# A change to a kernel

A Trainium2 kernel in Tile. Each change is traced through the code before it is run; then its result is given, and at the end why.

## The kernel

This version passes the check below.

~~~python
import math
from itertools import chain
import concourse.bass as bass
import concourse.tile as tile
from concourse import mybir, bass_isa
from concourse.masks import make_identity
F32 = mybir.dt.float32
F16 = mybir.dt.float16
BF16 = mybir.dt.bfloat16
I32 = mybir.dt.int32
AF = mybir.ActivationFunctionType
ALU = mybir.AluOpType
AX = mybir.AxisListType
PSUM = bass.MemoryType.PSUM
P = 128
D = 256
S = 1024
NT = S // P
H = 16
HD = 64
NPAIR = H // 2
E = 8
HID = 128
MH = 512
EPS = 1e-5
CX = 4.0
CQK = 8.0
AQK = CX * CQK
CV = 8.0
AV = CX * CV
CWO = 32.0
CW1 = 32.0
CG = 16.0
CW2 = 32.0
SEXP = 1.0 / (16.0 * AQK * AQK)
CM = 1024.0
LOGP = math.log(1024.0)
FILL = 0.85
JOBS = (0.75,)
GP = 4
BLD = 2
BU = 2
BH = 1
BAT = 3
PR = (0, 0, 0)
XP = 1
AP_ = 1
BWO = 1
PLO = 8
HACT = (0, 0, 1)
NPT = 3
BPT = 2
BPK = 4
LT = 1
LV = 5
class Job:
    def __init__(self, prep, comp):
        self.prep, self.comp, self.done = prep, comp, False
class Kernel:
    def __init__(self, tc, a, nb):
        self.tc, self.nc, self.a, self.nb = tc, tc.nc, a, nb
        self.n = 0
        self.fill, self.owed = [], 0.0
        self.jobs, self.job, self.job_owed = [], None, 0.0
    def tile(self, pool, shape, dt, tag, **kw):
        self.n += 1
        return pool.tile(shape, dt, tag=tag, name=f"{tag}_{self.n}", **kw)
    def S_(self):
        return self.tile(self.psS, [P, 1024], F32, "S")
    def C_(self):
        return self.tile(self.psC, [P, 512], F32, "C")
    def F_(self):
        return self.tile(self.psF, [P, 512], F32, "F")
    def run(self):
        tc = self.tc
        with tc.tile_pool(name="const", bufs=1) as self.cp, \
             tc.tile_pool(name="main", bufs=1) as self.mp, \
             tc.tile_pool(name="dram", bufs=1, space=bass.MemoryType.DRAM) as self.dp, \
             tc.tile_pool(name="psS", bufs=2, space=PSUM) as self.psS, \
             tc.tile_pool(name="psA", bufs=1, space=PSUM) as self.psA, \
             tc.tile_pool(name="psF", bufs=2, space=PSUM) as self.psF, \
             tc.tile_pool(name="psC", bufs=1, space=PSUM) as self.psC:
            self.x1d = [self.tile(self.dp, [S, D], F32, f"x1d{b}") for b in range(self.nb)]
            self.gd = self.tile(self.dp, [2 * self.nb, E, S], F32, "gd")
            self.av = self.psA.tile([P, 4, P], F32, tag="av", name="av")
            self.xa, self.h, self.ln1, self.late = {}, {}, {}, []
            with tc.tile_pool(name="setup", bufs=3) as self.sp:
                x0 = {i: self.load_x(0, i) for i in range(2)}
                self.setup_ffn()
                first, rest = self.front(0, x0), self.setup_attention()
                self.jobs += first
                while not first[-1].done:
                    self.job_step()
                self.finish(rest)
                self.add_bo()
            with tc.tile_pool(name="att", bufs=1) as self.ap:
                self.attention()
                self.drain()
                self.finish_jobs(self.jobs[:])
    def push(self, rank, g):
        at = len(self.fill)
        while at and self.fill[at - 1][0] > rank:
            at -= 1
        self.fill.insert(at, (rank, g))
        return g
    def pump(self, budget, job_budget):
        self.owed += budget
        while self.owed > 0 and self.fill:
            self.step()
        self.owed = min(self.owed, 1.0)
        self.job_owed += job_budget
        while self.job_owed > 0 and (self.job or self.jobs):
            self.job_step()
        self.job_owed = min(self.job_owed, 1.0)
    def step(self):
        item = self.fill[0]
        c = next(item[1], None)
        if c is None:
            self.fill.remove(item)
        else:
            self.owed -= c
    def job_step(self):
        if self.job is None:
            self.job = self.jobs.pop(0)
            for _ in self.job.prep:
                pass
        c = next(self.job.comp, None)
        if c is None:
            self.job.done, self.job = True, None
        else:
            self.job_owed -= c
            if self.jobs:
                next(self.jobs[0].prep, None)
    def drain(self, g=None):
        while self.fill and (g is None or any(x[1] is g for x in self.fill)):
            self.step()
    def finish_jobs(self, jobs):
        while not all(j.done for j in jobs):
            self.job_step()
    def finish(self, g):
        for _ in g:
            pass
    def split_w(self, src, scale, col, name, width):
        nc = self.nc
        C = src.shape[1]
        if name is None:
            hi = self.tile(self.sp, [P, C, width], F16, "sph", bufs=2)
            lo = self.tile(self.sp, [P, C, width], F16, "spl", bufs=2)
        else:
            hi = self.cp.tile([P, C, width], F16, tag=name + "h", name=name + "h")
            lo = self.cp.tile([P, C, width], F16, tag=name + "l", name=name + "l")
        def go():
            for c in range(C):
                if col is not None:
                    nc.vector.tensor_scalar(src[:, c, :], src[:, c, :], col[:, c:c + 1], scale, ALU.mult, ALU.mult)
                    nc.scalar.copy(hi[:, c, :], src[:, c, :])
                    nc.vector.tensor_tensor(lo[:, c, :], src[:, c, :], hi[:, c, :], ALU.subtract)
                else:
                    nc.scalar.mul(hi[:, c, :], src[:, c, :], scale)
                    nc.vector.scalar_tensor_tensor(lo[:, c, :], src[:, c, :], scale, hi[:, c, :],
                                                   ALU.mult, ALU.subtract)
                yield 0
        return hi, lo, go()
    def split_to(self, src, scale, col, dram, at):
        C, width = src.shape[1:]
        hi, lo, g = self.split_w(src, scale, col, None, width)
        yield from g
        for i, t in enumerate((hi, lo)):
            self.nc.sync.dma_start(dram[i, :, at:at + C * width].rearrange("p (c n) -> p c n", c=C), t[:])
    def split_now(self, *args):
        hi, lo, g = self.split_w(*args)
        for _ in g:
            pass
        return hi, lo
    def cols(self, ap, n, name):
        t = self.cp.tile([P, n], F32, tag=name, name=name)
        self.nc.sync.dma_start(t[:], ap.rearrange("(c p) -> p c", p=P), allow_slow_non_contiguous=True)
        return t
    def load_w(self, ap, c, width):
        t = self.tile(self.sp, [P, c, width], F32, "wload")
        self.nc.sync.dma_start(t[:], ap.rearrange("(c p) n -> p c n", p=P))
        return t
    def bias_cols(self, w, bcol, scale, base, name):
        nc = self.nc
        n = base.shape[1]
        out = self.cp.tile([P, n], F32, tag=name, name=name)
        ps = self.av[:, 0, :]
        for i in range(n):
            for kc in range(2):
                nc.tensor.matmul(ps[:, i:i + 1], w[:, kc, i * P:(i + 1) * P], bcol[:, kc:kc + 1],
                                 start=(kc == 0), stop=(kc == 1))
        nc.vector.tensor_tensor(out[:], ps[:, :n], base[:], ALU.add)
        nc.vector.tensor_scalar(out[:], out[:], scale, None, ALU.mult)
        return out
    def row_bcast(self, ap, n, name):
        t = self.cp.tile([P, n], F32, tag=name, name=name)
        self.nc.sync.dma_start(t[:], ap.rearrange("(o n) -> o n", o=1).broadcast_to([P, n]))
        return t
    def setup_ffn(self):
        nc, a, cp = self.nc, self.a, self.cp
        self.ident = cp.tile([P, P], F32, tag="ident", name="ident")
        make_identity(nc, self.ident[:])
        gw = self.tile(self.sp, [P, 2, E], F32, "gwl", bufs=1)
        nc.sync.dma_start(gw[:], a["gW"].rearrange("(c p) n -> p c n", p=P))
        self.rs = self.row_bcast(a["rs"], 1, "rs")
        wf = self.tile(self.sp, [P, E + 1, 512], F32, "wf", bufs=1)
        for kc in range(2):
            nc.sync.dma_start(wf[:, :E, kc * HID:(kc + 1) * HID],
                              a["W1f"][:, kc * P:(kc + 1) * P, :].rearrange("e p h -> p e h"))
            nc.sync.dma_start(wf[:, E, kc * HID:(kc + 1) * HID], a["Ws1"][kc * P:(kc + 1) * P, :])
        self.b1 = cp.tile([P, E + 1], F32, tag="b1f", name="b1f")
        nc.sync.dma_start(self.b1[:, :E], a["b1f"].rearrange("e p -> p e"), allow_slow_non_contiguous=True)
        nc.sync.dma_start(self.b1[:, E:], a["bs1"].rearrange("(p o) -> p o", o=1), allow_slow_non_contiguous=True)
        nc.sync.dma_start(wf[:, :E, 2 * HID:], a["W2f"].rearrange("e p n -> p e n"))
        nc.sync.dma_start(wf[:, E, 2 * HID:], a["Ws2"])
        b2 = self.tile(self.sp, [E + 1, 1, D], F32, "b2f", bufs=1)
        nc.sync.dma_start(b2[:E, 0, :], a["b2f"])
        nc.sync.dma_start(b2[E:E + 1, 0, :], a["bs2"].rearrange("(o n) -> o n", o=1))
        self.gw = self.split_now(gw, CW1, None, "gw", E)
        self.wfs = cp.tile([P, E + 1, 2, 512], F16, tag="wfs", name="wfs")
        for e in range(E + 1):
            nc.scalar.mul(self.wfs[:, e, 0, :], wf[:, e, :], CW1)
            nc.vector.scalar_tensor_tensor(self.wfs[:, e, 1, :], wf[:, e, :], CW1, self.wfs[:, e, 0, :],
                                           ALU.mult, ALU.subtract)
        self.b2h = cp.tile([E + 1, D], F16, tag="b2h", name="b2h")
        self.b2l = cp.tile([E + 1, D], F16, tag="b2l", name="b2l")
        nc.scalar.mul(self.b2h[:], b2[:, 0, :], CW2)
        nc.vector.scalar_tensor_tensor(self.b2l[:], b2[:, 0, :], CW2, self.b2h[:], ALU.mult, ALU.subtract)
        self.rank = cp.tile([P, NT, E], F32, tag="rank", name="rank")
        nc.gpsimd.iota(self.rank[:], [[0, NT], [-1, E]], base=E, channel_multiplier=0,
                       allow_small_or_imprecise_dtypes=True)
        self.gth = cp.tile([E + 1, S], F16, tag="gth", name="gth")
        self.gtl = cp.tile([E + 1, S], F16, tag="gtl", name="gtl")
        nc.gpsimd.memset(self.gth[:], CG)
        nc.gpsimd.memset(self.gtl[:], 0.0)
    def setup_attention(self):
        nc, a, cp = self.nc, self.a, self.cp
        self.mk = cp.tile([1, 2, P], F16, tag="mk", name="mk")
        nc.gpsimd.memset(self.mk[:], 0.0)
        nc.gpsimd.memset(self.mk[:, 0, P - 1:P], -999.0)
        nc.gpsimd.memset(self.mk[:, 1, 0:1], 1.0 / SEXP)
        self.V = []
        for i in range(2):
            t = cp.tile([P, NT, 2, 129], F16, tag=f"V{i}", name=f"V{i}")
            nc.gpsimd.memset(t[:, :, :, 64:65], 1.0)
            self.V.append(t)
        yield 0
        self.wqd = self.tile(self.dp, [NPAIR, P, 3, 2, 2, P], F16, "wqd")
        self.bqkv = []
        for i, n in enumerate("qkv"):
            s = self.cols(a[f"ln{n}_s"], 2, f"ln{n}s")
            bc = self.cols(a[f"ln{n}_b"], 2, f"ln{n}b")
            base = self.cols(a[f"b{n}"], NPAIR, f"b{n}base")
            w = self.load_w(a[f"W{n}"], 2, H * HD)
            bias = self.bias_cols(w, bc, AQK if i < 2 else AV, base, f"bias{n}")
            yield 0
            hi, lo, g = self.split_w(w, CQK if i < 2 else CV, s, None, H * HD)
            yield from g
            for l, t in enumerate((hi, lo)):
                for kc in range(2):
                    nc.sync.dma_start(self.wqd[:, :, i, l, kc].rearrange("c p n -> p c n"),
                                      t[:, kc].rearrange("p (c n) -> p c n", c=NPAIR))
            self.bqkv.append(bias)
        self.wod = self.tile(self.dp, [2, P, 8 * D], F16, "wod")
        w = self.load_w(a["Wo"], 8, D)
        self.bo = self.row_bcast(a["bo"], D, "bo")
        bv = self.tile(self.sp, [P, NPAIR, P], F32, "bvb", bufs=1)
        nc.vector.tensor_copy(bv[:], self.bqkv[2][:].unsqueeze(2).to_broadcast([P, NPAIR, P]))
        ps = self.av[:, 2:4, :].rearrange("p a b -> p (a b)")
        for c in range(NPAIR):
            nc.tensor.matmul(ps, bv[:, c, :], w[:, c, :], start=(c == 0), stop=(c == NPAIR - 1))
        nc.vector.scalar_tensor_tensor(self.bo[:], ps, 1.0 / AV, self.bo[:], ALU.mult, ALU.add)
        yield from self.split_to(w, CWO, None, self.wod, 0)
        s = self.cols(a["lnm_s"], 2, "lnms")
        bc = self.cols(a["lnm_b"], 2, "lnmb")
        base = self.cols(a["b1"], 4, "b1base")
        w = self.load_w(a["W1"], 2, MH)
        self.mb1 = self.bias_cols(w, bc, 1.0, base, "mb1")
        hi, lo, g = self.split_w(w, CW1, s, "mw1", MH)
        yield from g
        self.mw1 = hi, lo
        w = self.load_w(a["W2"], 4, D)
        hi, lo, g = self.split_w(w, CW2, None, "mw2", D)
        yield from g
        self.mw2 = hi, lo
        self.mb2 = self.row_bcast(a["b2"], D, "mb2")
    def stats(self, x, mv, r, twice=False):
        nc = self.nc
        for t in range(4):
            st = self.tile(self.mp, [P, 6], F32, "bst", bufs=2)
            nc.vector.bn_stats(st[:], x[:, t, :])
            nc.vector.bn_aggr(mv[:, t, :], st[:])
            if t % 2:
                yield 0
        k = 2 if twice else 1
        v = self.tile(self.mp, [P, 4, 2], F32, "var", bufs=2)[:, :, :k]
        nc.vector.tensor_scalar(v[:, :, 0], mv[:, :, 1], EPS, None, ALU.add)
        if twice:
            nc.vector.scalar_tensor_tensor(v[:, :, 1], v[:, :, 0], EPS, mv[:, :, 1], ALU.mult, ALU.add)
        o = r[:, :, :k]
        u = self.tile(self.mp, [P, 4, 2], F32, "rsq", bufs=2)[:, :, :k]
        nc.vector.tensor_scalar(o.bitcast(I32), v.bitcast(I32), 1, None, ALU.logical_shift_right)
        nc.vector.tensor_scalar(o.bitcast(I32), o.bitcast(I32), -1, 0x5f3759df, ALU.mult, ALU.add)
        for _ in range(3):
            nc.vector.tensor_tensor(u, o, o, ALU.mult)
            nc.vector.scalar_tensor_tensor(u, u, -0.5, v, ALU.mult, ALU.mult)
            nc.vector.scalar_tensor_tensor(o, u, 1.5, o, ALU.add, ALU.mult)
        nc.vector.tensor_scalar(o[:, :, k - 1], o[:, :, k - 1], CX, None, ALU.mult)
        yield 0
    def ln_tiles(self, name, bufs=2):
        return (self.tile(self.mp, [P, 4, 2], F32, name + "mv", bufs=bufs),
                self.tile(self.mp, [P, 4, 2], F32, name + "r", bufs=bufs))
    def transposed(self, x, mv, r, xt, dma):
        nc = self.nc
        for g in range(0, 4, 2):
            xn = self.tile(self.mp, [P, 2, D], F32, "ld", bufs=BLD)
            for t in range(2):
                i = g + t
                nc.vector.tensor_scalar(xn[:, t, :], x[:, i, :], mv[:, i, 0:1], r[:, i:i + 1],
                                        ALU.subtract, ALU.mult)
            if dma:
                st = self.tile(self.mp, [P, 2, 2, D], F16, "xs", bufs=2)
                nc.scalar.copy(st[:, :, 0], xn[:])
                (nc.gpsimd if XP else nc.vector).tensor_tensor(st[:, :, 1], xn[:], st[:, :, 0], ALU.subtract)
                nc.sync.dma_start_transpose(xt[:, g:g + 2].rearrange("p t i c -> p (t i) c"),
                                            st[:].rearrange("p t i c -> p (t i c)"))
            else:
                ps = self.F_()
                pv = ps[:].rearrange("p (t k c) -> p t k c", t=2, k=2)
                for t in range(2):
                    for kc in range(2):
                        nc.tensor.transpose(pv[:, t, kc, :], xn[:, t, kc * P:(kc + 1) * P], self.ident[:])
                nc.scalar.copy(xt[:, g:g + 2, 0:2, :], pv)
                nc.vector.tensor_tensor(xt[:, g:g + 2, 2:4, :], pv, xt[:, g:g + 2, 0:2, :], ALU.subtract)
            yield 0
    def half_tile(self):
        return self.tile(self.mp, [P, 4, 4, P], F16, "xF", bufs=2)
    def mm3(self, out, wh, wl, xh, xl, first=True, last=True):
        mm = self.nc.tensor.matmul
        mm(out, wh, xh, start=first, stop=False)
        mm(out, wh, xl, start=False, stop=False)
        mm(out, wl, xh, start=False, stop=last)
    def router(self, xt, slot, half):
        nc, wk = self.nc, self.mp
        gh, gl = self.gw
        n = 4
        ps = self.F_()
        for t in range(n):
            o = ps[:, t * E:(t + 1) * E]
            for kc in range(2):
                self.mm3(o, xt[:, t, kc, :], xt[:, t, 2 + kc, :], gh[:, kc, :], gl[:, kc, :],
                         first=(kc == 0), last=(kc == 1))
        def new(tag):
            return self.tile(wk, [P, n, E], F32, tag)[:]
        def new1(tag):
            return self.tile(wk, [P, n], F32, tag)[:]
        rank = self.rank[:, :n]
        sc = new("sc")
        nc.scalar.activation(sc, ps[:, :n * E].rearrange("p (t e) -> p t e", e=E), AF.Exp, scale=-1.0 / (CX * CW1))
        nc.vector.tensor_scalar(sc, sc, 1.0, None, ALU.add)
        nc.vector.reciprocal(sc, sc)
        nc.vector.tensor_scalar(sc, sc, self.rs[:], None, ALU.mult)
        yield 0
        tops, ones = [], []
        cur = sc
        for i in range(2):
            m = new1(f"top{i}")
            nc.vector.tensor_reduce(m, cur, AX.X, ALU.max)
            eq = new("eq")
            nc.vector.tensor_tensor(eq, cur, m.unsqueeze(2).to_broadcast([P, n, E]), ALU.is_equal)
            nc.vector.tensor_tensor(eq, eq, rank, ALU.mult)
            f = new1("first")
            nc.vector.tensor_reduce(f, eq, AX.X, ALU.max)
            oh = new(f"oh{i}")
            nc.vector.tensor_tensor(oh, rank, f.unsqueeze(2).to_broadcast([P, n, E]), ALU.is_equal)
            tops.append(m)
            ones.append(oh)
            if i == 0:
                nxt = new("sc2")
                nc.vector.scalar_tensor_tensor(nxt, oh, -1e30, sc, ALU.mult, ALU.add)
                cur = nxt
            yield 0
        den = new1("den")
        nc.vector.tensor_tensor(den, tops[0], tops[1], ALU.add)
        nc.vector.reciprocal(den, den)
        nc.vector.tensor_scalar(den, den, CG, None, ALU.mult)
        g = new("gates")
        for i in range(2):
            nc.vector.tensor_tensor(tops[i], tops[i], den, ALU.mult)
            nc.vector.tensor_tensor(ones[i], ones[i], tops[i].unsqueeze(2).to_broadcast([P, n, E]), ALU.mult)
        nc.vector.tensor_tensor(g, ones[0], ones[1], ALU.add)
        yield 0
        gt = self.tile(wk, [E, 512], F32, "ld", bufs=BLD)
        ps = self.F_()
        for t in range(4):
            nc.tensor.transpose(ps[:E, t * P:(t + 1) * P], g[:, t, :], self.ident[:])
        o = slice(half * 512, half * 512 + 512)
        nc.scalar.copy(gt[:], ps[:E, :])
        nc.sync.dma_start(self.gd[slot, :, o], gt[:])
        nc.scalar.copy(self.gth[:E, o], gt[:])
        nc.vector.tensor_tensor(self.gtl[:E, o], gt[:], self.gth[:E, o], ALU.subtract)
        yield 0
    def ffn(self, x, slot, half, burst, before=None, after=None):
        nc, wk = self.nc, self.mp
        mm = nc.tensor.matmul
        xt = None
        def prep():
            nonlocal xt
            mv, r = self.ln_tiles("f")
            yield from self.stats(x(), mv, r)
            xt = self.half_tile()
            yield from self.transposed(x(), mv, r[:, :, 0], xt, not burst)
            yield from self.router(xt, slot, half)
        def first(q, out):
            qs = slice(half * 512 + q * 256, half * 512 + q * 256 + 256)
            u = self.tile(wk, [P, E + 1, 256], F32, "u", bufs=BU)
            ts = slice(q * 2, q * 2 + 2)
            for es in ((0, 1, 2, 3), (4, 5, 6, 7), (8,)) if burst else ((0, 1), (2, 3), (4, 5), (6, 7), (8,)):
                ps = self.S_() if burst else self.F_()
                for i, e in enumerate(es):
                    o = ps[:, i * 256:i * 256 + 256]
                    for kc in range(2):
                        ks = slice(kc * HID, (kc + 1) * HID)
                        self.mm3(o.rearrange("p (t c) -> p t c", t=2), self.wfs[:, e, 0, ks], self.wfs[:, e, 1, ks],
                                 xt[:, ts, kc, :], xt[:, ts, 2 + kc, :], first=(kc == 0), last=(kc == 1))
                    nc.scalar.activation(u[:, e, :], o, AF.Gelu if burst else AF.Identity, bias=self.b1[:, e:e + 1],
                                         scale=1.0 / (CX * CW1))
                yield 0.65 * len(es)
            if not burst:
                nc.scalar.activation(u[:], u[:], AF.Gelu)
            hp = self.tile(wk, [P, 2, E + 1, 256], F16, "hp", bufs=BH)
            for g in range(4):
                es = slice(g * 2, g * 2 + 2)
                gb = self.tile(wk, [P, 2, 256], F32, "gb", bufs=2)
                nc.sync.dma_start(gb[:], self.gd[slot, es, qs].unsqueeze(0).broadcast_to([P, 2, 256]))
                (nc.gpsimd if g < GP else nc.vector).tensor_tensor(u[:, es], u[:, es], gb[:], ALU.mult)
                nc.scalar.copy(hp[:, 0, es], u[:, es])
                nc.vector.tensor_tensor(hp[:, 1, es], u[:, es], hp[:, 0, es], ALU.subtract)
                yield 0
            nc.scalar.mul(hp[:, 0, E], u[:, E], CG)
            nc.vector.scalar_tensor_tensor(hp[:, 1, E], u[:, E], CG, hp[:, 0, E], ALU.mult, ALU.subtract)
            out.append(hp)
            yield 0
        def second(q, hp):
            acc = self.C_()
            for e in range(E + 1):
                wh, wl = self.wfs[:, e, 0, 256:], self.wfs[:, e, 1, 256:]
                for t in range(2):
                    ts = slice(t * P, (t + 1) * P)
                    o = acc[:, t * D:(t + 1) * D]
                    mm(o, hp[:, 0, e, ts], wh, start=(e == 0 and t == 0), stop=False, skip_group_check=True)
                    mm(o, hp[:, 0, e, ts], wl, start=False, stop=False, skip_group_check=True)
                    mm(o, hp[:, 1, e, ts], wh, start=False, stop=False, skip_group_check=True)
                    if e == E:
                        tg = slice(half * 512 + q * 256 + t * P, half * 512 + q * 256 + (t + 1) * P)
                        mm(o, self.gth[:, tg], self.b2h[:], start=False, stop=False, skip_group_check=True)
                        mm(o, self.gth[:, tg], self.b2l[:], start=False, stop=False, skip_group_check=True)
                        mm(o, self.gtl[:, tg], self.b2h[:], start=False, stop=True, skip_group_check=True)
                yield 0.65
            xs = x()[:, q * 2:q * 2 + 2, :].rearrange("p t d -> p (t d)")
            nc.vector.scalar_tensor_tensor(xs, acc[:], 0.5 / (CG * CW2), xs, ALU.mult, ALU.add)
        def comp():
            hid = []
            yield from first(0, hid)
            yield from first(1, hid)
            yield from second(0, hid[0])
            yield from second(1, hid[1])
            yield from after()
        return Job(prep(), comp())
    def half_of(self, a, half):
        return a[half * 512:half * 512 + 512].rearrange("(t p) d -> p t d", p=P)
    def load_x(self, b, half):
        x = self.tile(self.mp, [P, 4, D], F32, "x", bufs=2)
        self.nc.sync.dma_start(x[:], self.half_of(self.a["x"][b], half))
        return x
    def front(self, b, xs=None):
        nc = self.nc
        self.ln1[b] = []
        xs = xs or {}
        def job(half):
            def x():
                if half not in xs:
                    xs[half] = self.load_x(b, half)
                return xs[half]
            def after():
                nc.sync.dma_start(self.half_of(self.x1d[b], half), x()[:])
                ln = self.ln_tiles("a", 6)
                self.ln1[b].append(ln)
                yield from self.stats(x(), *ln, True)
                if b == 0:
                    yield from self.front_ln(b, half, x())
            return self.ffn(x, 2 * b, half, b == 0, after=after)
        return [job(0), job(1)]
    def front_ln(self, b, half, x=None):
        nc, mp = self.nc, self.mp
        if half == 0:
            self.h[b] = self.tile(mp, [P, NT, D], F32, "h", bufs=2)
            self.xa[b] = self.tile(mp, [P, NT, 4, P], F16, "xA")
        hs = slice(half * 4, half * 4 + 4)
        h, xa = self.h[b][:, hs], self.xa[b][:, hs]
        if x is None:
            x = h
            nc.sync.dma_start(h, self.half_of(self.x1d[b], half))
        mv, r = self.ln1[b][half]
        yield from self.transposed(x, mv, r[:, :, 1], xa, b > 0)
        for t in range(4):
            nc.vector.tensor_scalar(h[:, t, :], x[:, t, :], mv[:, t, 0:1], r[:, t, 0:1], ALU.subtract, ALU.mult)
        self.late.append(h)
        if b:
            self.add_bo()
        yield 0
    def add_bo(self):
        for h in self.late:
            self.nc.gpsimd.tensor_tensor(h, h, self.bo[:].unsqueeze(1).to_broadcast([P, 4, D]), ALU.add)
        self.late = []
    def project_qk(self, b, p):
        nc = self.nc
        xa = self.xa[b]
        w = self.tile(self.mp, [P, 3, 2, 2, P], F16, "wq", bufs=2)
        nc.sync.dma_start(w[:], self.wqd[p])
        self.wq[b, p] = w
        st = self.staged[b, p] = []
        for i in range(2):
            wh, wl, bias = w[:, i, 0], w[:, i, 1], self.bqkv[i]
            hi = self.tile(self.ap, [P, S], F16, "qk"[i] + "hi", bufs=2 - i)
            lo = self.tile(self.ap, [P, S], F16, "qk"[i] + "lo", bufs=1 + i)
            for g in range(2):
                o = slice(g * 512, g * 512 + 512)
                ps = self.F_()
                for kc in range(2):
                    self.mm3(ps[:].rearrange("p (t c) -> p t c", t=4), wh[:, kc], wl[:, kc],
                             xa[:, g * 4:g * 4 + 4, kc, :], xa[:, g * 4:g * 4 + 4, 2 + kc, :],
                             first=(kc == 0), last=(kc == 1))
                nc.scalar.activation(hi[:, o], ps[:], AF.Identity, bias=bias[:, p:p + 1], scale=1.0)
                nc.vector.scalar_tensor_tensor(lo[:, o], ps[:], bias[:, p:p + 1], hi[:, o], ALU.add, ALU.subtract)
                yield 1.3
            st += [hi, lo]
    def stack(self, b, p, j):
        dma = self.nc.sync.dma_start
        qh, ql, kh, kl = self.staged[b, p]
        r = slice(j * 64, j * 64 + 64)
        A = self.tile(self.ap, [P, S], F16, "A", bufs=2)
        C = self.tile(self.ap, [P, S], F16, "C", bufs=2)
        dma(A[0:64, :], qh[r, :])
        dma(A[64:128, :], ql[r, :])
        dma(C[0:64, :], kh[r, :])
        dma(C[64:128, :], kh[r, :])
        self.stacks[b, p, j] = A, C, qh[r, :], kl[r, :]
    def project_v(self, b, p):
        nc = self.nc
        xa = self.xa[b]
        V = self.V[(b * NPAIR + p) % 2]
        w = self.wq.pop((b, p))
        wh, wl = w[:, 2, 0], w[:, 2, 1]
        for g in range(2):
            ps = self.F_()
            for t in range(4):
                for kc in range(2):
                    self.mm3(ps[:, t * P:(t + 1) * P], xa[:, g * 4 + t, kc, :], xa[:, g * 4 + t, 2 + kc, :], wh[:, kc], wl[:, kc],
                             first=(kc == 0), last=(kc == 1))
            src = ps[:].rearrange("p (t j d) -> p t j d", t=4, j=2)
            vs = V[:, g * 4:g * 4 + 4]
            nc.scalar.copy(vs[:, :, :, 0:64], src)
            nc.vector.tensor_tensor(vs[:, :, :, 65:129], src, vs[:, :, :, 0:64], ALU.subtract)
            yield 1.4
    def att_transposed(self, b, p, att):
        nc = self.nc
        st = self.tile(self.ap, [P, 2, S], F16, "pk", bufs=BPK)
        av = att[:].rearrange("p t d -> p (t d)")
        nc.scalar.copy(st[:, 0], av)
        (nc.gpsimd if AP_ else nc.vector).tensor_tensor(st[:, 1], av, st[:, 0], ALU.subtract)
        aT = self.tile(self.ap, [P, 2, S], F16, "aT", bufs=BAT)
        nc.sync.dma_start_transpose(aT[:].rearrange("p i (t c) -> p (i t) c", c=P), st[:].rearrange("p i k -> p (i k)"))
        self.aT[b, p] = aT[:, 0], aT[:, 1]
        yield 0.3
    def scores(self, i):
        nc, ap = self.nc, self.ap
        mm = nc.tensor.matmul
        b, p, j, t = self.chunks[i]
        A, C, qh, kl = self.stacks[b, p, j]
        qs = slice(t * P, (t + 1) * P)
        ps = self.S_()
        for h in range(2):
            mm(ps[:, h * 512:h * 512 + 512], A[:, qs], C[:, h * 512:h * 512 + 512], start=True, stop=False,
               skip_group_check=True)
        if t == 0:
            mm(ps[:, S - P:], self.mk[:, 1, :], self.mk[:, 0, :], start=False, stop=False, skip_group_check=True)
        for h in range(2):
            mm(ps[:, h * 512:h * 512 + 512], qh[:, qs], kl[:, h * 512:h * 512 + 512], start=False, stop=True,
               skip_group_check=True)
        mx = self.tile(ap, [P, 2], F32, "mx", bufs=4)
        nc.vector.tensor_reduce(mx[:, 0:1], ps[:], AX.X, ALU.max)
        nc.scalar.activation(mx[:, 1:2], mx[:, 0:1], AF.Copy, scale=-SEXP, bias=LOGP)
        pt = self.tile(ap, [P, S], F32, "pt", bufs=BPT)
        nc.scalar.activation(pt[:], ps[:], AF.Exp, bias=mx[:, 1:2], scale=SEXP)
        self.live[i] = pt
    def turned(self, i):
        nc = self.nc
        pt = self.live[i]
        pk = self.tile(self.ap, [P, 2, S], F16, "pk", bufs=BPK)
        if HACT[i % len(HACT)]:
            nc.scalar.copy(pk[:, 0], pt[:])
        else:
            nc.vector.tensor_copy(pk[:, 0], pt[:])
        s = PLO * P
        if PLO:
            nc.gpsimd.tensor_tensor(pk[:, 1, :s], pt[:, :s], pk[:, 0, :s], ALU.subtract)
        if PLO < NT:
            nc.vector.tensor_tensor(pk[:, 1, s:], pt[:, s:], pk[:, 0, s:], ALU.subtract)
        pT = self.tile(self.ap, [P, 2 * NT, P], F16, "pT", bufs=NPT)
        nc.sync.dma_start_transpose(pT[:], pk[:].rearrange("p i k -> p (i k)"))
        self.live[i] = pT
    def values(self, i):
        nc, ap = self.nc, self.ap
        mm = nc.tensor.matmul
        b, p, j, t = self.chunks[i]
        pT = self.live.pop(i)
        V = self.V[(b * NPAIR + p) % 2]
        o = self.av[:, t % 4, :]
        for k in range(NT):
            vhi = V[:, k, j, 0:65]
            mm(o[:, 0:65], pT[:, k, :], vhi, start=(k == 0), stop=False, skip_group_check=True)
            mm(o[:, 0:64], pT[:, k, :], V[:, k, j, 65:129], start=False, stop=False, skip_group_check=True)
            mm(o[:, 0:65], pT[:, NT + k, :], vhi, start=False, stop=(k == NT - 1), skip_group_check=True)
        if t == 0 and j == 0:
            self.att[b, p] = self.tile(ap, [P, NT, P], F32, "at")
        if t % 2:
            w = self.av[:, t % 4 - 1:t % 4 + 1, :]
            rc = self.tile(ap, [P, 2], F32, "rc", bufs=2)
            nc.vector.reciprocal(rc[:], w[:, :, 64])
            nc.vector.tensor_tensor(self.att[b, p][:, t - 1:t + 1, j * 64:j * 64 + 64], w[:, :, 0:64],
                                    rc[:].unsqueeze(2).to_broadcast([P, 2, 64]), ALU.mult)
    def attention(self):
        self.staged, self.stacks, self.aT, self.live, self.att, self.wq = {}, {}, {}, {}, {}, {}
        self.chunks = [(b, p, j, t) for b in range(self.nb) for p in range(NPAIR) for j in range(2)
                       for t in range(NT)]
        N = len(self.chunks)
        self.finish(self.project_qk(0, 0))
        self.finish(self.project_v(0, 0))
        self.stack(0, 0, 0)
        fronts, backs = {}, {}
        for k in range(1, min(3, self.nb)):
            fronts[k] = self.front(k)
            self.jobs += fronts[k]
        for i in range(N + LV):
            if i < N:
                b, p, j, t = self.chunks[i]
                nxt = (b, p + 1) if p + 1 < NPAIR else (b + 1, 0)
                more = nxt[0] < self.nb
                if j == 0 and t == 0:
                    if p + 1 == NPAIR and more:
                        self.finish_jobs(fronts[b + 1])
                        if b - 1 in backs:
                            self.finish_jobs(backs[b - 1])
                        self.push(1, self.front_ln(b + 1, 0))
                        self.push(1, self.front_ln(b + 1, 1))
                    if more:
                        qk = self.push(1, self.project_qk(*nxt))
                if j == 0 and t == 1:
                    self.stack(b, p, 1)
                if j == 0 and t == 6 and more:
                    pv = self.push(3, self.project_v(*nxt))
                if j == 1 and t == 2 and more:
                    self.drain(qk)
                    self.stack(*nxt, 0)
                if j == 1 and t == NT - 1 and more:
                    self.drain(pv)
            if 0 <= i - LT < N:
                with self.tc.high_priority(offset=PR[0]):
                    self.turned(i - LT)
            if i < N:
                with self.tc.high_priority(offset=PR[1]):
                    self.scores(i)
            self.pump(FILL, JOBS[b % len(JOBS)])
            if 0 <= i - LV < N:
                b, p, j, t = self.chunks[i - LV]
                with self.tc.high_priority(offset=PR[2]):
                    self.values(i - LV)
                if t == NT - 1 and j == 1:
                    self.push(2, self.att_transposed(b, p, self.att.pop((b, p))))
                    if p % 2:
                        self.push(2, self.outproj(b, p - 1))
                    if p == NPAIR - 1:
                        backs[b] = self.back(b)
                        self.push(2, self.queue(backs[b]))
                        if b + 3 < self.nb:
                            fronts[b + 3] = self.front(b + 3)
                            self.push(2, self.queue(fronts[b + 3]))
    def outproj(self, b, p):
        nc, mp = self.nc, self.mp
        h = self.h[b]
        w = self.tile(mp, [P, 2, 2, D], F16, "wo", bufs=BWO)
        nc.sync.dma_start(w[:], self.wod[:, :, p * D:p * D + 2 * D].rearrange("i p (c n) -> p i c n", c=2))
        aT = [self.aT.pop((b, p + c)) for c in range(2)]
        for g in range(4):
            ps = self.F_()
            for t in range(2):
                ts = slice((g * 2 + t) * P, (g * 2 + t + 1) * P)
                for c in range(2):
                    self.mm3(ps[:, t * D:(t + 1) * D], aT[c][0][:, ts], aT[c][1][:, ts], w[:, 0, c], w[:, 1, c],
                             first=(c == 0), last=(c == 1))
                yield 0.65
            hv = h[:, g * 2:g * 2 + 2, :].rearrange("p t d -> p (t d)")
            nc.vector.scalar_tensor_tensor(hv, ps[:], 1.0 / (AV * CWO), hv, ALU.mult, ALU.add)
    def queue(self, jobs):
        self.jobs += jobs
        yield 0
    def back(self, b):
        nc, mp = self.nc, self.mp
        h = self.h[b]
        burst = b == self.nb - 1
        def half_h(half):
            return lambda: h[:, half * 4:half * 4 + 4]
        def after(half):
            nc.sync.dma_start(self.half_of(self.a["out"][b], half), half_h(half)())
            yield 0
        return ([self.mlp(b, half, half_h(half)(), burst) for half in range(2)] +
                [self.ffn(half_h(half), 2 * b + 1, half, burst, after=lambda half=half: after(half))
                 for half in range(2)])
    def mlp(self, b, half, h, burst):
        nc, mp = self.nc, self.mp
        w1h, w1l = self.mw1
        w2h, w2l = self.mw2
        xt = None
        def prep():
            nonlocal xt
            mv, r = self.ln_tiles("f")
            yield from self.stats(h, mv, r)
            xt = self.half_tile()
            yield from self.transposed(h, mv, r[:, :, 0], xt, not burst)
            for g in range(0, 4, 2):
                y = self.tile(mp, [P, 2, D], F32, "ld", bufs=BLD)
                nc.sync.dma_start(y[:], self.half_of(self.x1d[b], half)[:, g:g + 2])
                hv = h[:, g:g + 2, :]
                nc.gpsimd.tensor_tensor(hv, hv, y[:], ALU.add)
                nc.gpsimd.tensor_tensor(hv, hv, self.mb2[:].unsqueeze(1).to_broadcast([P, 2, D]), ALU.add)
                yield 0
        def first(q, out):
            ts = slice(q * 2, q * 2 + 2)
            u = self.tile(mp, [P, E + 1, 256], F32, "u", bufs=BU)
            for g in range(2):
                ps = self.F_()
                for i in range(2):
                    c = g * 2 + i
                    cs = slice(c * P, (c + 1) * P)
                    o = ps[:, i * 256:i * 256 + 256]
                    for kc in range(2):
                        self.mm3(o.rearrange("p (t c) -> p t c", t=2), w1h[:, kc, cs], w1l[:, kc, cs],
                                 xt[:, ts, kc, :], xt[:, ts, 2 + kc, :], first=(kc == 0), last=(kc == 1))
                    nc.scalar.activation(u[:, c, :], o, AF.Gelu_apprx_tanh if burst else AF.Identity,
                                         bias=self.mb1[:, c:c + 1], scale=1.0 / (CX * CW1))
                yield 1.3
            if not burst:
                nc.scalar.activation(u[:, :4], u[:, :4], AF.Gelu_apprx_tanh)
            hp = self.tile(mp, [P, 2, E + 1, 256], F16, "hp", bufs=BH)
            nc.scalar.mul(hp[:, 0, :4], u[:, :4], CG)
            nc.vector.scalar_tensor_tensor(hp[:, 1, :4], u[:, :4], CG, hp[:, 0, :4], ALU.mult, ALU.subtract)
            out.append(hp)
            yield 0
        def second(q, hp):
            acc = self.C_()
            for t in range(2):
                ts = slice(t * P, (t + 1) * P)
                for c in range(4):
                    self.mm3(acc[:, t * D:(t + 1) * D], hp[:, 0, c, ts], hp[:, 1, c, ts], w2h[:, c, :], w2l[:, c, :],
                             first=(c == 0), last=(c == 3))
                yield 1.3
            hv = h[:, q * 2:q * 2 + 2, :].rearrange("p t d -> p (t d)")
            nc.vector.scalar_tensor_tensor(hv, acc[:], 1.0 / (CG * CW2), hv, ALU.mult, ALU.add)
        def comp():
            hid = []
            yield from first(0, hid)
            yield from first(1, hid)
            yield from second(0, hid[0])
            yield from second(1, hid[1])
        return Job(prep(), comp())
_MAP = {"x": "L0_attn_x", "gW": "L0_ffn_gate_W", "W1f": "L0_ffn_W1", "b1f": "L0_ffn_b1", "W2f": "L0_ffn_W2",
        "b2f": "L0_ffn_b2", "Ws1": "L0_ffn_Ws1", "bs1": "L0_ffn_bs1", "Ws2": "L0_ffn_Ws2", "bs2": "L0_ffn_bs2",
        "rs": "L0_ffn_route_scale"}
for _n in ("lnq_s", "lnq_b", "Wq", "bq", "lnk_s", "lnk_b", "Wk", "bk", "lnv_s", "lnv_b", "Wv", "bv", "Wo", "bo",
           "lnm_s", "lnm_b", "W1", "b1", "W2", "b2"):
    _MAP[_n] = "L0_attn_" + _n
def kernel(**inputs):
    import numpy as _np
    import concourse.bacc as _bacc
    from concourse.bass_utils import run_bass_kernel_spmd as _run
    nc = _bacc.Bacc("TRN2", target_bir_lowering=False, num_devices=1)
    arrays, aps = {}, {}
    for short, name in _MAP.items():
        v = _np.ascontiguousarray(inputs[name])
        if v.ndim == 0:
            v = v.reshape(1)
        arrays[f"in_{name}_dram"] = v
        aps[short] = nc.dram_tensor(f"in_{name}_dram", v.shape, mybir.dt.from_np(v.dtype), kind="ExternalInput").ap()
    shape = arrays["in_L0_attn_x_dram"].shape
    aps["out"] = nc.dram_tensor("out_0_dram", shape, F32, kind="ExternalOutput").ap()
    with tile.TileContext(nc, schedule_with_timeline_sim=True) as tc:
        Kernel(tc, aps, shape[0]).run()
    r = _run(nc, [arrays], core_ids=[0])
    return r.results[0]["out_0_dram"]
~~~

## The check

Each version is built for the chip and then run in the instruction-level simulator with its race detector on. The run must end, and the outputs must be finite and agree with the reference within bounds. A version can fail by a data race, a semaphore race, a deadlock, NaN or inf, wrong values, a read of memory that it has not written, or a refusal by the build. The simulator fills memory that was never written with NaN and refuses most reads of bytes that still belong to an earlier tile. Tile gives a tile its slot at its first write; tiles of one tag take their slots in the order in which the code first writes them, while other ready work may be reordered; a deadlock over slots is found when the kernel is built.

## Change 1, to the kernel above

~~~diff
--- before.py
+++ after.py
@@ -35,6 +35,7 @@
 SEXP = 1.0 / (16.0 * AQK * AQK)
 CM = 1024.0
 LOGP = math.log(1024.0)
+EV = 0
 FILL = 0.85
 JOBS = (0.75,)
 GP = 4
@@ -54,14 +55,15 @@
 LT = 1
 LV = 5
 class Job:
-    def __init__(self, prep, comp):
-        self.prep, self.comp, self.done = prep, comp, False
+    def __init__(self, quarters, prep, first, gate, second, after=None, dep=None):
+        self.quarters, self.prep, self.first, self.gate, self.second = quarters, prep, first, gate, second
+        self.after, self.dep, self.done = after, dep, False
 class Kernel:
     def __init__(self, tc, a, nb):
         self.tc, self.nc, self.a, self.nb = tc, tc.nc, a, nb
         self.n = 0
         self.fill, self.owed = [], 0.0
-        self.jobs, self.job, self.job_owed = [], None, 0.0
+        self.jobs, self.job_owed, self.runner, self.idle = [], 0.0, self.run_jobs(), True
     def tile(self, pool, shape, dt, tag, **kw):
         self.n += 1
         return pool.tile(shape, dt, tag=tag, name=f"{tag}_{self.n}", **kw)
@@ -89,14 +91,14 @@
                 self.setup_ffn()
                 first, rest = self.front(0, x0), self.setup_attention()
                 self.jobs += first
-                while not first[-1].done:
-                    self.job_step()
+                self.finish_jobs(first)
                 self.finish(rest)
                 self.add_bo()
             with tc.tile_pool(name="att", bufs=1) as self.ap:
                 self.attention()
                 self.drain()
                 self.finish_jobs(self.jobs[:])
+                self.finish_jobs(self.last)
     def push(self, rank, g):
         at = len(self.fill)
         while at and self.fill[at - 1][0] > rank:
@@ -109,7 +111,7 @@
             self.step()
         self.owed = min(self.owed, 1.0)
         self.job_owed += job_budget
-        while self.job_owed > 0 and (self.job or self.jobs):
+        while self.job_owed > 0 and not (self.idle and not self.jobs):
             self.job_step()
         self.job_owed = min(self.job_owed, 1.0)
     def step(self):
@@ -120,17 +122,45 @@
         else:
             self.owed -= c
     def job_step(self):
-        if self.job is None:
-            self.job = self.jobs.pop(0)
-            for _ in self.job.prep:
+        self.job_owed -= next(self.runner)
+    def run_jobs(self):
+        pend = []
+        def prep_next():
+            if not (pend and pend[0][0] is not job) and self.jobs and (self.jobs[0].dep is None or self.jobs[0].dep.done):
+                next(self.jobs[0].prep, None)
+        def flush():
+            while pend:
+                job, q, g = pend.pop()
+                for c in g:
+                    prep_next()
+                    yield c
+                if q == job.quarters[-1]:
+                    for c in job.after() if job.after else ():
+                        yield c
+                    job.done = True
+        while True:
+            if not self.jobs:
+                yield from flush()
+                self.idle = True
+                while not self.jobs:
+                    yield 0
+            self.idle = False
+            job = self.jobs.pop(0)
+            if job.dep and not job.dep.done:
+                yield from flush()
+            for _ in job.prep:
                 pass
-        c = next(self.job.comp, None)
-        if c is None:
-            self.job.done, self.job = True, None
-        else:
-            self.job_owed -= c
-            if self.jobs:
-                next(self.jobs[0].prep, None)
+            for q in job.quarters:
+                u = self.tile(self.mp, [P, E + 1, 256], F32, "u", bufs=BU)
+                for c in job.first(q, u):
+                    prep_next()
+                    yield c
+                yield from flush()
+                hp = self.tile(self.mp, [P, 2, E + 1, 256], F16, "hp", bufs=BH)
+                for c in job.gate(q, u, hp):
+                    prep_next()
+                    yield c
+                pend.append((job, q, job.second(q, hp)))
     def drain(self, g=None):
         while self.fill and (g is None or any(x[1] is g for x in self.fill)):
             self.step()
@@ -400,7 +430,7 @@
         nc.scalar.copy(self.gth[:E, o], gt[:])
         nc.vector.tensor_tensor(self.gtl[:E, o], gt[:], self.gth[:E, o], ALU.subtract)
         yield 0
-    def ffn(self, x, slot, half, burst, before=None, after=None):
+    def ffn(self, x, slot, half, burst, after, dep=None):
         nc, wk = self.nc, self.mp
         mm = nc.tensor.matmul
         xt = None
@@ -411,9 +441,7 @@
             xt = self.half_tile()
             yield from self.transposed(x(), mv, r[:, :, 0], xt, not burst)
             yield from self.router(xt, slot, half)
-        def first(q, out):
-            qs = slice(half * 512 + q * 256, half * 512 + q * 256 + 256)
-            u = self.tile(wk, [P, E + 1, 256], F32, "u", bufs=BU)
+        def first(q, u):
             ts = slice(q * 2, q * 2 + 2)
             for es in ((0, 1, 2, 3), (4, 5, 6, 7), (8,)) if burst else ((0, 1), (2, 3), (4, 5), (6, 7), (8,)):
                 ps = self.S_() if burst else self.F_()
@@ -423,12 +451,17 @@
                         ks = slice(kc * HID, (kc + 1) * HID)
                         self.mm3(o.rearrange("p (t c) -> p t c", t=2), self.wfs[:, e, 0, ks], self.wfs[:, e, 1, ks],
                                  xt[:, ts, kc, :], xt[:, ts, 2 + kc, :], first=(kc == 0), last=(kc == 1))
-                    nc.scalar.activation(u[:, e, :], o, AF.Gelu if burst else AF.Identity, bias=self.b1[:, e:e + 1],
-                                         scale=1.0 / (CX * CW1))
+                    if burst or e >= EV:
+                        nc.scalar.activation(u[:, e, :], o, AF.Gelu if burst else AF.Identity,
+                                             bias=self.b1[:, e:e + 1], scale=1.0 / (CX * CW1))
+                    else:
+                        nc.vector.tensor_scalar(u[:, e, :], o, 1.0 / (CX * CW1), self.b1[:, e:e + 1],
+                                                ALU.mult, ALU.add)
                 yield 0.65 * len(es)
             if not burst:
                 nc.scalar.activation(u[:], u[:], AF.Gelu)
-            hp = self.tile(wk, [P, 2, E + 1, 256], F16, "hp", bufs=BH)
+        def gate(q, u, hp):
+            qs = slice(half * 512 + q * 256, half * 512 + q * 256 + 256)
             for g in range(4):
                 es = slice(g * 2, g * 2 + 2)
                 gb = self.tile(wk, [P, 2, 256], F32, "gb", bufs=2)
@@ -439,7 +472,6 @@
                 yield 0
             nc.scalar.mul(hp[:, 0, E], u[:, E], CG)
             nc.vector.scalar_tensor_tensor(hp[:, 1, E], u[:, E], CG, hp[:, 0, E], ALU.mult, ALU.subtract)
-            out.append(hp)
             yield 0
         def second(q, hp):
             acc = self.C_()
@@ -459,14 +491,7 @@
                 yield 0.65
             xs = x()[:, q * 2:q * 2 + 2, :].rearrange("p t d -> p (t d)")
             nc.vector.scalar_tensor_tensor(xs, acc[:], 0.5 / (CG * CW2), xs, ALU.mult, ALU.add)
-        def comp():
-            hid = []
-            yield from first(0, hid)
-            yield from first(1, hid)
-            yield from second(0, hid[0])
-            yield from second(1, hid[1])
-            yield from after()
-        return Job(prep(), comp())
+        return Job(range(2), prep(), first, gate, second, after, dep)
     def half_of(self, a, half):
         return a[half * 512:half * 512 + 512].rearrange("(t p) d -> p t d", p=P)
     def load_x(self, b, half):
@@ -714,9 +739,10 @@
         def after(half):
             nc.sync.dma_start(self.half_of(self.a["out"][b], half), half_h(half)())
             yield 0
-        return ([self.mlp(b, half, half_h(half)(), burst) for half in range(2)] +
-                [self.ffn(half_h(half), 2 * b + 1, half, burst, after=lambda half=half: after(half))
-                 for half in range(2)])
+        m = [self.mlp(b, half, half_h(half)(), burst) for half in range(2)]
+        self.last = [self.ffn(half_h(half), 2 * b + 1, half, burst, lambda half=half: after(half), m[half])
+                     for half in range(2)]
+        return m + self.last
     def mlp(self, b, half, h, burst):
         nc, mp = self.nc, self.mp
         w1h, w1l = self.mw1
@@ -735,9 +761,8 @@
                 nc.gpsimd.tensor_tensor(hv, hv, y[:], ALU.add)
                 nc.gpsimd.tensor_tensor(hv, hv, self.mb2[:].unsqueeze(1).to_broadcast([P, 2, D]), ALU.add)
                 yield 0
-        def first(q, out):
+        def first(q, u):
             ts = slice(q * 2, q * 2 + 2)
-            u = self.tile(mp, [P, E + 1, 256], F32, "u", bufs=BU)
             for g in range(2):
                 ps = self.F_()
                 for i in range(2):
@@ -752,10 +777,9 @@
                 yield 1.3
             if not burst:
                 nc.scalar.activation(u[:, :4], u[:, :4], AF.Gelu_apprx_tanh)
-            hp = self.tile(mp, [P, 2, E + 1, 256], F16, "hp", bufs=BH)
+        def gate(q, u, hp):
             nc.scalar.mul(hp[:, 0, :4], u[:, :4], CG)
             nc.vector.scalar_tensor_tensor(hp[:, 1, :4], u[:, :4], CG, hp[:, 0, :4], ALU.mult, ALU.subtract)
-            out.append(hp)
             yield 0
         def second(q, hp):
             acc = self.C_()
@@ -767,13 +791,7 @@
                 yield 1.3
             hv = h[:, q * 2:q * 2 + 2, :].rearrange("p t d -> p (t d)")
             nc.vector.scalar_tensor_tensor(hv, acc[:], 1.0 / (CG * CW2), hv, ALU.mult, ALU.add)
-        def comp():
-            hid = []
-            yield from first(0, hid)
-            yield from first(1, hid)
-            yield from second(0, hid[0])
-            yield from second(1, hid[1])
-        return Job(prep(), comp())
+        return Job(range(2), prep(), first, gate, second)
 _MAP = {"x": "L0_attn_x", "gW": "L0_ffn_gate_W", "W1f": "L0_ffn_W1", "b1f": "L0_ffn_b1", "W2f": "L0_ffn_W2",
         "b2f": "L0_ffn_b2", "Ws1": "L0_ffn_Ws1", "bs1": "L0_ffn_bs1", "Ws2": "L0_ffn_Ws2", "bs2": "L0_ffn_bs2",
         "rs": "L0_ffn_route_scale"}
~~~

### Trace

1. The hunks, in order.
- `EV = 0`: new constant, used only in ffn `first`.
- `Job` now holds quarters, prep, first, gate, second, after, dep.
- `__init__`: `self.runner = self.run_jobs()`, `self.idle = True`.
- `run`: `finish_jobs(first)`; a final `finish_jobs(self.last)`.
- `pump`: loop condition uses `idle`.
- `run_jobs`: new trace order; tags "u" (bufs 2) and "hp" (bufs 1) are allocated here; `second` is deferred through `pend`.
- `ffn`: new signature; `first(q, u)`, `gate(q, u, hp)`; `comp` removed. Touches u, hp, gb, gd, gth/gtl, PSUM tags S, F, C.
- `back`: the ffn of each half gets `dep=m[half]`.
- `mlp`: same split; `comp` removed.
No shape, pool size or PSUM bank count changes.

2. The VectorE branch. `if burst or e >= EV` is always true with EV = 0, so the `tensor_scalar` is never traced. `first` emits the same instructions as before.

3. Runner by hand for front(0), jobs J0, J1.
- J0 prep runs whole. first(0) with `pend` empty: `prep_next` advances J1 prep. flush is empty. gate(0): 5 more J1 prep steps. pend = [(J0,0)].
- first(1): `pend[0][0] is job`, so prep is allowed. flush pops (J0,0) and traces second(0). gate(1). pend = [(J0,1)].
- J1 is popped, then first(J1,0). flush traces second(J0,1) and after(J0), and sets done. gate(J1,0), first(J1,1), second(J1,0), gate(J1,1).
- Jobs are empty: flush traces second(J1,1) and after(J1), sets done, `idle = True`, then `yield 0`. `finish_jobs(first)` ends.
`job` inside `flush` is local to it; `prep_next` reads the runner's `job`, which is bound before any call.

4. Tag "hp", one slot. Is a new hp written while the old one has untraced readers? `yield from flush()` stands before `hp = self.tile(...)`, so every `second` reading the old hp is traced ahead of the gate's first write. The slot hand-over follows code order. Tag "u", two slots: u(n) is last read in gate(n), before u(n+2) is written. Tag "C", one bank: each acc is closed by its `scalar_tensor_tensor` inside the same `second`.

5. gth/gtl. `router` writes `self.gth[:E, o]` for its half; ffn `second` reads `self.gth[:, tg]` of its half at e == E. Can a router overwrite columns that a deferred second still needs? Two kinds of prep exist.
- Full prep of the popped job X, with the previous job's second(1) pending. A clash needs two adjacent ffn jobs of one half. `front` returns halves 0, 1; `back` returns mlp0, mlp1, ffn0, ffn1. Every list is appended whole, so adjacent ffn jobs alternate halves: f1(b) followed by front half 0 writes columns 0:512 while 768:1024 are pending.
- Early prep of the job after X. During first(X,0), `pend[0][0] is not job` blocks it. In flush the entry is popped, so prep of Y advances during second(W,1), where W and Y can share a half (W = f0, X = f1, Y = front half 0). ffn second yields 9 times, giving 9 prep steps, and `prep_next` runs after each yield. Prep yields: stats 3, transposed 2, router 5. The write `nc.scalar.copy(self.gth[:E, o], gt[:])` lies in step 10. Steps 1–8 come before e = 8; the e = 8 matmuls reading gth are traced before step 9. Step 10 comes in gate(X,0), after all of W's reads. The order holds by this count, provided Y's prep starts from zero, which it does: Y becomes `jobs[0]` only when X is popped.

6. Tag "x", two slots. W = front half 0, X = half 1, Y = next front half 0. Y's step 1 calls `load_x` during second(W,1), after its e = 0 yield. That third x needs W's slot, whose readers (the `xs` update, the x1d store on the sync queue, stats) are traced later. Is this met? Batch 0: the jobs list is empty behind J1, so no Y. In `attention`, `fronts[1]` and `fronts[2]` are queued together when nb ≥ 3: jobs [A0, A1, B0, B1]. W = A0, X = A1, Y = B0. In flush of (A0,1), `pend` is empty after the pop and B0 has no dep, so `next(B0.prep)` runs `self.stats(x(), ...)`, which loads x of B0. Live tiles: x(A0), x(A1), x(B0): three on two slots.

7. Does that close a cycle? x(B0) needs x(A0) released; x(A1) is read until after(A1). x(A0)'s remaining work: the rest of second(A0,1), which needs hp and the C bank it already holds; `after`, which takes "amv"/"ar" (6 slots), "bst", "var" and "rsq" (2 slots each). B0's 9 prep steps are traced earlier and write "bst" tiles: stats runs four `bn_stats(st[:], x[:, t, :])` on x(B0), then "var" and "rsq". after(A0) then calls `self.stats(x(), *ln, True)`, whose "bst" tiles come later in code. Tiles of one tag are first written in code order, so A0's `bn_stats`, which read x(A0), cannot write before B0's bst tiles are written. B0's `bn_stats` need x(B0) loaded, the load needs x(A0)'s slot, and that slot is released only after A0's `bn_stats`. The other slot, x(A1), is released by after(A1)'s stats, also later in "bst" order. The cycle is closed for nb ≥ 3.

8. Contrast with the old order: during A1's comp, B0's prep took the slot of x(A0), whose `after` was already complete. The new code moves after(A0) behind B0's prep. The old code also wrote two hp on one slot without a cycle, since second(0) needed no tag ordered behind hp(1)'s write; here "bst" supplies that ordering.

9. The batch count is not printed. The loop `range(1, min(3, self.nb))`, the `b + 3 < self.nb` branch and six "a" slots point to several batches. For nb ≤ 2 no three front jobs follow each other and the cycle is absent.

10. Remaining places.
- dep: jobs m0, m1, f0, f1. f0's prep starts during second(m0,1)? `dep.done` is false there, so it is blocked until m0's last h update is traced. For f1, m1 is done at the flush in f0 quarter 0. h reads follow the mlp writes.
- "xF", two slots: Y's xt reuses W's slot, last read in first(W,1), which is earlier.
- Termination: `finish_jobs(self.jobs[:])` drives the final flush that stores `out`.
- `front_ln(b+1)` follows `finish_jobs(fronts[b + 1])`, and done is set after `after`, so x1d and ln1 exist.

11. Weighing. No illegal operand, no space growth, and gth/gtl order holds by one step. The one fault found is the slot cycle of step 7: x(B0) waits on x(A0), whose readers queue behind B0's "bst" writes. It depends on code order alone, so it would be reported at build, before any simulation. It rests on nb ≥ 3, which is likely but not printed. The forecast is a deadlock.

Verdict before the run: it deadlocks (chance of passing: 17 in 100).

### Result

The version deadlocked.

~~~text
DeadlockException: Deadlock detected!
Tile x_881_6431 (needed by I-6432, InstDMACopy from kernel.py::499) is waiting for a slot of tag 'x' of pool 'main' (bufs=2); all of that tag's slots are held by x_581_4327, x_612_4459.
Tile wo_1268_9133 (needed by I-9134, InstDMACopy from kernel.py::718) is waiting for a slot of tag 'wo' of pool 'main' (bufs=1); all of that tag's slots are held by wo_963_6967.
Tile wq_1222_8843 (needed by I-8844, InstDMACopy from kernel.py::545) is waiting for a slot of tag 'wq' of pool 'main' (bufs=2); all of that tag's slots are held by wq_1116_8079, wq_904_6593.
Tile gb_1053_7724 (needed by I-7725, InstDMACopy from kernel.py::468) is waiting for a slot of tag 'gb' of pool 'main' (bufs=2); all of that tag's slots are held by gb_1051_7714, gb_1052_7719.
If the tiles on a line above must be live at the same time, raise bufs= for their tag or give some of them another tag.
  line 815, in kernel: with tile.TileContext(nc, schedule_with_timeline_sim=True) as tc:
~~~

## Trying a fix

Steps 6 and 7 found it: x_881 is B0's load, and x_581 and x_612 belong to A0 and A1. The wo, wq and gb lines are likely queued behind it. Popping the entry before its second ends opens prep_next's gate; holding it until done keeps deferral.

~~~diff
--- before.py
+++ after.py
@@ -131,5 +131,5 @@
         def flush():
             while pend:
-                job, q, g = pend.pop()
+                job, q, g = pend[0]
                 for c in g:
                     prep_next()
@@ -139,4 +139,5 @@
                         yield c
                     job.done = True
+                pend.pop()
         while True:
             if not self.jobs:
~~~

While A0's last second and after are traced, pend[0] still names A0 and the runner's job is A1, so B0's prep waits; its bst and F tiles then follow A0's last reads. An entry of the running job still allows prep. If jobs arrive during the idle flush, the other x slot is already finished. No space is added. The risk is another ordering fault hidden by this one; none was found. Chance of passing: 88 in 100.

The patched version passed the check.

The run confirms that holding the entry in `pend` removes the deadlock and that no second fault lay behind it; the patched version was not run on a chip. It does not test the "bst" edge alone, nor how the wo, wq and gb waits hang on the load, which stays likely. The patch cures the order. It gives up the next job's prep during a previous job's last `second`, even where no "x" tile is involved.

## Why change 1 failed

Tiles of one tag are first written in code order, as the check's text says, so a load must not be needed by an earlier "bst" write when the load's slot waits on a later one. The guard `pend[0][0] is not job` would have kept that order, but `pend.pop()` emptied the list first.

In the original passing kernel `comp` ended with `yield from after()`, before the third job's prep was stepped.

On a chip. The build stops while the instructions are being ordered, so no program exists and nothing reaches a chip.

The trace in hindsight. Steps 6 and 7 decided it, and the counts of step 5 on which they rest hold: prep yields 3 + 2 + 5 = 10, and ffn `second` yields 9.

Step 9 left the batch count open. The tile numbers likely settle nb ≥ 3, since the two loads of batch 0 are made at the start of `run`. Step 8's reason why the old single "hp" slot formed no cycle was argued, not run. Neither the message nor the passing run of the patched version isolates the "bst" edge. The "F" tag likely adds another: the third job's router first calls `F_()` in prep step 6, within `second(W,1)`, and again in `gate(X,0)`, both ahead of the "F" tiles of `first(X,1)`, which would carry the wait to later work.

To carry over. When a change defers the last stage of a job and prefetches the next job behind a guard on a pending list, check whether the entry is still in the list while its instructions are traced. Then count the live tiles of each tag at the prefetch's first write against `bufs`, and check whether the holders' remaining readers write a tag that the prefetch writes first.
